# A change to a kernel

A Trainium2 kernel in raw Bass. Each change is traced through the code before it is run; then its result is given, and at the end why.

## The inputs

From the reference program:

~~~python
kernel_name = 'mk_prb_d1_jaxref_r2_d10c29'
_drawn_inputs = setup_inputs
def setup_inputs(seed: int=0):
    np.random.seed(seed)
    _w = jnp.asarray
    def _L0_attn_setup():
        import jax, jax.numpy as jnp
        import numpy as np
        B, S, D, H = (4, 1024, 512, 16)
        HD = D // H
        key = jax.random.key(seed)
        ks = jax.random.split(key, 5)
        s = 1.0 / np.sqrt(D)
        return {'x': jax.random.normal(ks[0], (B, S, D), dtype=jnp.float32), 'W_attn': jax.random.normal(ks[1], (D, 3 * D), dtype=jnp.float32) * s, 'b_attn': jnp.zeros((3 * D,), dtype=jnp.float32), 'W_proj': jax.random.normal(ks[2], (D, D), dtype=jnp.float32) * s, 'b_proj': jnp.zeros((D,), dtype=jnp.float32)}
    _L0_attn_in = _L0_attn_setup()
    def _L0_ffn_setup():
        import jax, jax.numpy as jnp
        import numpy as np
        BLOCK = 16
        _GRID = jnp.array([0.0, 0.5, 1.0, 1.5, 2.0, 3.0, 4.0, 6.0], dtype=jnp.float32)
        _MID = jnp.array([0.25, 0.75, 1.25, 1.75, 2.5, 3.5, 5.0], dtype=jnp.float32)
        def fp4_quant_dequant(x):
            shape = x.shape
            xb = x.reshape(shape[:-1] + (shape[-1] // BLOCK, BLOCK))
            scale = jnp.max(jnp.abs(xb), axis=-1, keepdims=True) / 6.0
            scale = jnp.maximum(scale, jnp.float32(1e-12))
            xn = xb / scale
            idx = jnp.searchsorted(_MID, jnp.abs(xn))
            q = _GRID[idx] * jnp.sign(xn) * scale
            return q.reshape(shape)
        def fp4_linear(x, w):
            xq = fp4_quant_dequant(x)
            wq = fp4_quant_dequant(w)
            return jnp.einsum('bsk,nk->bsn', xq, wq)
        key = jax.random.key(seed)
        k1, k2, k3, k4 = jax.random.split(key, 4)
        H, I = (512, 1408)
        x = jax.random.normal(k1, (4, 2048, H), dtype=jnp.float32)
        w_gate = jax.random.normal(k2, (I, H), dtype=jnp.float32) * 0.02
        w_up = jax.random.normal(k3, (I, H), dtype=jnp.float32) * 0.02
        w_down = jax.random.normal(k4, (H, I), dtype=jnp.float32) * 0.02
        return {'x': x, 'w_gate': w_gate, 'w_up': w_up, 'w_down': w_down}
    _L0_ffn_in = _L0_ffn_setup()
    _d = {'L0_attn_x': _L0_attn_in['x'], 'L0_attn_W_attn': _L0_attn_in['W_attn'], 'L0_attn_b_attn': _L0_attn_in['b_attn'], 'L0_attn_W_proj': _L0_attn_in['W_proj'], 'L0_attn_b_proj': _L0_attn_in['b_proj'], 'L0_ffn_w_gate': _L0_ffn_in['w_gate'], 'L0_ffn_w_up': _L0_ffn_in['w_up'], 'L0_ffn_w_down': _L0_ffn_in['w_down']}
    _x0 = _d['L0_attn_x']
    _d['L0_attn_x'] = jax.random.normal(jax.random.fold_in(jax.random.key(seed), 1), (8, 1024, 512), dtype=_x0.dtype)
    del _x0
    return _d
def setup_inputs(seed=0):
    import zlib
    import numpy as np
    out = dict(_drawn_inputs(seed))
    spreads = {'L0_attn_b_attn': (0.0, 0.1), 'L0_attn_b_proj': (0.0, 0.1)}
    factors = {}
    for name, (base, spread) in spreads.items():
        noise = np.random.default_rng([zlib.crc32(name.encode()), seed]).standard_normal(out[name].shape)
        drawn = base * np.exp(spread * noise) if base else spread * noise
        out[name] = jnp.asarray(drawn.astype(out[name].dtype))
    for name, factor in factors.items():
        out[name] = (out[name] * factor).astype(out[name].dtype)
    return out
~~~

## The kernel

This version passes the check below. Parts that the changes do not touch are left out, as marked.

~~~python
from contextlib import ExitStack
import concourse.bass as bass
from concourse import mybir
P = 128
ALU = mybir.AluOpType
ACT = mybir.ActivationFunctionType
AX = mybir.AxisListType
F32 = mybir.dt.float32
F32R = mybir.dt.float32r
BF16 = mybir.dt.bfloat16
HEADS = 16
EPS = 1e-5
MASKED = -1e30
# ... lines 14 to 21 left out
    def after(self, name, shape, dt=F32):
# ... lines 23 to 32 left out
def attention(nc, ctx, banks, memory, shared, x, w_attn, b_attn, w_proj, b_proj, w_gate, w_up, w_down, qk_scratch, ones_scratch,
              inv_scratch, wp_scratch, acc, wq):
    B, S, D = x.shape
    HD = D // HEADS
    KC = D // P
    ST = S // P
    HG = P // HD
    G = HEADS // HG
    PAIRS = HEADS // 2
    HP = 2 * HD
    QC = 512
    NQ = S // QC
# ... lines 45 to 50 left out
    def parts_of(kt):
        first, parts = kt * P + DIAG, []
        while S - first >= QC - P:
            n = min(QC, S - first)
            parts += [(range(h, h + 1), first, n) for h in range(2)]
            first += n
        if first < S:
            parts.append((range(2), first, S - first))
        return [*parts, (range(2), kt * P, min(DIAG, S - kt * P))]
# ... lines 60 to 62 left out
    ST_RING, SLOTS, XR, RES = 3, 4, 4, 6
# ... lines 64 to 68 left out
    PT_COLS = 2 * P * sum(ST - k for k in range(RINGED - 1))
# ... lines 70 to 100 left out
    AHEAD = 2 * NQ
    QK = [(g, r, c) for c in range(NQ) for g in range(AHEAD // 2) for r in range(2)]
    QK += [(g, r, c) for g in range(AHEAD // 2, G) for r in range(2) for c in range(NQ)]
    GROUP0 = max(i for i, (g, _, _) in enumerate(QK) if g == 0) + 1
# ... lines 105 to 107 left out
    PROJ = [(use.rstrip("0123456789"), int(use.lstrip("TQKV"))) for use in PROJ]
    DENSE = [use for use in PROJ if use[0] != "T"] + [("P", k) for k in range(ST)]
    DN = {use: i for i, use in enumerate(DENSE)}
    ND = len(DENSE)
    assert NQ == 2 and XR == PER and AHEAD == ST - XR and len(QK) == NQK and len(PROJ) == NQK + ST + ST - XR
    assert ND % 2 == 0
    F = w_gate.shape[0]
    FC = F // P
# ... lines 116 to 118 left out
    LEFT = [(UP, FC - 1), *((DOWN, u) for u in range(B - 1, FC))]
    REST = [(0, FC - B + 1, GATE, B - 1), (FC - B + 1, B - 1, UP, B - 1)]
    assert UNITS == B * PER_BATCH + 1 and D == KC * P and PER_BATCH == 4 and len(LEFT) == PER_BATCH + 1
    NB = D // BLK
    sb = memory.after
    def sem(name):
        return ctx.enter_context(nc.semaphore(name))
    norm_stats = sb("norm_stats", [P, B * ST, 2])
    wa = sb("wa", [P, 2, KC, 3 * D], F32R)
    stack01 = sb("stack01", [P, 2, 4, S], F32R)
    left01 = memory.over("left01", [P, 2, 4, S], F32, "stack01")
    arena = sb("arena", [P, 2, KC, S], F32R)
    stage = sb("stage", [P, 2, 2, QC])
    v = sb("v", [P, ST, D])
    pt = sb("pt", [P, PT_COLS])
    mx = sb("mx", [P, P])
    mr = sb("mr", [TILES, 2, P], F32R)
    xs = sb("xs", [P, XR, D])
    yt = sb("yt", [P, G, S])
    yt_low = memory.over("yt_low", [P, G, S], F32R, "yt")
    wp = sb("wp", [P, KC, D])
    row_mask = memory.over("row_mask", [P, S], BF16, "wp")
    bqk = sb("bqk", [P, 2 * G])
    bvc = sb("bvc", [P, KC])
    bp = sb("bp", [P, D])
    st6 = sb("st6", [P, 2, 6])
    mv = sb("mv", [P, ST, 2])
    den = sb("den", [P, 2 * S // P])
    inv = sb("inv", [P, 2 * S // P])
    rob = sb("rob", [P, 4, D])
    ones = sb("ones", [P, HD])
    ident = sb("ident", [P, P])
    identb = sb("identb", [P, P], BF16)
    causal = sb("causal", [P, P], BF16)
    small = sb("small", [P, 3])
    eps, carrier, mhalf = (small[:, i:i + 1] for i in range(3))
    shared.xsc = sb("xsc", [P, 3, D // BLK])
    ps_s = banks.enter_context(nc.psum_tensor("ps_s", [P, S], F32))
    ps_st = banks.enter_context(nc.psum_tensor("ps_st", [P, ST_RING, 512], F32))
    ps_y = banks.enter_context(nc.psum_tensor("ps_y", [P, QC], F32))
# ... lines 159 to 168 stand in the diff
    bn_tile = sem("a_bn_tile")
    var_eps = sem("a_var_eps")
    rstd = sem("a_rstd")
    normed = sem("a_normed")
    kept = sem("a_kept")
    d_full = sem("a_d_full")
    t_full = sem("a_t_full")
    t_hi, t_lo = sem("a_t_hi"), sem("a_t_lo")
    qk_hi, qk_lo = sem("a_qk_hi"), sem("a_qk_lo")
    qk_out = [sem(f"a_qk_out{i}") for i in range(2)]
    v_done = sem("a_v_done")
    stack_in = [sem(f"a_stack_in{i}") for i in range(SLOTS)]
    s_full = sem("a_s_full")
    row_mask_in = sem("a_row_mask_in")
    row_zeroed = sem("a_row_zeroed")
# ... lines 184 to 193 left out
    bias_cols, bias_full, bias_sum = sem("a_bias_cols"), sem("a_bias_full"), sem("a_bias_sum")
# ... lines 195 to 201 left out
    p_hi, p_lo, p_out, p_in = sem("a_p_hi"), sem("a_p_lo"), sem("a_p_out"), sem("a_p_in")
# ... lines 203 to 213 left out
    ONE = 1
    assert ST - RES == 2
    LOOPED = [*x_in, bn_part, bn_tile, var_eps, rstd, normed, kept, d_full, t_full, t_hi, t_lo, qk_hi, qk_lo, *qk_out,
              v_done, *stack_in, s_full, s_max, m_full, m_hi, m_lo, m_in, st_full, st_exp, pv_done, summed_up, first_sums, den_full,
              den_copy, den_in, inverted, last_inverted, inv_out, inv_in, y_div, y_hi, y_lo_first, y_lo_last, p_in, *res_in, o_res, o_sum, *o_out,
              *q_in, q_chain, q_t, q_abs, q_d, q_q, q_full, q_hi, q_lo, *q_out]
    DMA = 16
    LOADS = 7
    def res_tile(k, final):
        i = res_place(k, final)
        return res[:, i] if i < 2 else stage[:, :, :, :].rearrange("p a c n -> p (a c) n")[:, i - 2]
    def res_place(k, final):
        return k % 2 if final else k % RES
    def res_turn(b, k, final):
        if final:
# ... lines 229 to 236 stand in the diff
    SPLIT = G - 1
    def wp_halves(slot):
        return stack01[:, slot].rearrange("p a (c n) -> p (a c) n", n=D)[:, 0:2 * SPLIT]
    yt_high = stack01[:, 1, 0:SPLIT]
    assert G == 4 and D * 2 == S
    OUT_BANKS = 3
    def bank(kind, i):
        if kind == "P":
            return [ps_dense[:, 0], ps_dense[:, 1], ps_s[:, QC:S]][i % OUT_BANKS]
        return ps_dense[:, DN[kind, i] % 2]
# ... lines 247 to 250 left out
        first = (2 * p + h) * HD
# ... lines 252 to 265 left out
    def exps(kt):
        cols = (ST - kt) * P
        a = pt[:, PT0[kt]:PT0[kt] + 2 * cols] if kt < RINGED else tail[:, TAIL0[kt]:TAIL0[kt] + 2 * cols]
# ... lines 269 to 274 left out
        first = (h + 2 * s) * HD
# ... lines 276 to 278 left out
    def scores_bank(p, n):
        if n % 2 == 0:
            return ps_s[:, :]
        return ps_st[:, ST_RING - 1] if p == 0 or (p == 1 and n < AHEAD_OF_ALL) else ps_dense[:, 0]
    def maxima_bank(p):
        return ps_s[:, 0:P] if p == 0 else ps_dense[:, 0, 0:P]
    def y_bank(p):
        return ps_dense[:, 1] if p % 2 == 0 else ps_y[:, :]
# ... lines 287 to 289 left out
    unit_space = [pt[:, i * 5 * D:(i + 1) * 5 * D].rearrange("p (a n) -> p a n", a=5) for i in range(2)]
    unit_scales = [pt[:, 10 * D + i * 3 * NB:10 * D + (i + 1) * 3 * NB].rearrange("p (a n) -> p a n", a=3) for i in range(2)]
# ... lines 292 to 297 left out
        matrix, first = rest
# ... lines 299 to 308 left out
        return (3, 4) if final else (2, 3)
    def filled(eng, b, kind, i):
        eng.wait_ge(d_full, ONE + b * ND + DN[kind, i] + 1)
    def x_bank(t):
        return ps_st[:, t % ST_RING]
    TWOS = [("QK", 8, 0), ("QK", 8, 2), ("QK", 9, 1), ("QK", 10, 0), ("QK", 10, 2), ("QK", 11, 1), ("QK", 12, 0), ("QK", 12, 2)]
    BESIDE = {at: [(0, 2 * i), (0, 2 * i + 1)] for i, at in enumerate(TWOS)}
    BESIDE["QK", 14, 0] = "MAX"
    for i, at in enumerate([("QK", 14, 1), ("QK", 15, 1), ("V", 6, 1)]):
        BESIDE[at] = [(1, 2 * i), (1, 2 * i + 1)]
    assert len(TWOS) * 2 == TILES and AHEAD_OF_ALL >= EARLY + FLAT[:FLAT.index("S0")].count("T")
    NEEDS = {("QK", i): (c + 1) * PER for i, (_, _, c) in enumerate(QK)}
    NEEDS.update({("V", t): t + 1 for t in range(ST)})
    def batches(eng, body):
        with eng.Fori(0, B - 1) as b:
            body(b, False)
        body(B - 1, True)
    def batches_in_line(body):
        for b in range(B):
            body(b, b == B - 1)
    def rest_of(b):
        for first, end, matrix, unit in REST:
            if first <= b < end:
                return matrix, unit - first
    def batches_and_rest_in_line(body):
        for first, end, matrix, unit in REST:
            for b in range(first, end):
                body(b, False, (matrix, unit - first))
        body(B - 1, True, None)
    def batches_and_rest(eng, body):
        for first, end, matrix, unit in REST:
            with eng.Fori(first, end) as b:
                body(b, False, (matrix, unit - first))
        body(B - 1, True, None)
# ... lines 343 to 350 stand in the diff
            sp.sem_inc(s, ONE)
        sp.dma_start(bvc[:, :], b_attn[2 * D:3 * D].rearrange("(g p) -> p g", p=P),
                     allow_slow_non_contiguous=True).then_inc(b_load, DMA)
        sp.dma_start(bqk[:, :], b_attn[0:2 * D].rearrange("(g p) -> p g", p=P),
                     allow_slow_non_contiguous=True).then_inc(b_load, DMA)
        sp.dma_start(bp[:, :], b_proj.unsqueeze(0).to_broadcast([P, D])).then_inc(b_load, DMA)
# ... lines 357 to 363 stand in the diff
        def body(b, final, rest):
            for t in range(XR, ST):
                load_x(b, t)
            def load_unit(i):
                matrix, u = unit_of(b, rest, i)
                space = unit_space[i % 2][:, 0]
                if matrix == DOWN:
                    space = space.rearrange("p (r n) -> p r n", n=P)
                sp.dma_start(space, weights(matrix, u)).then_inc(q_in[i % 2], DMA)
            def store_unit(i):
                matrix, u = unit_of(b, rest, i)
# ... lines 375 to 380 left out
            def stack_loads(p):
# ... lines 382 to 385 left out
                loads.append((stack(p)[KS:KM, 2:4], ones_scratch.unsqueeze(1).to_broadcast([2, 2, S])))
# ... lines 387 to 398 left out
            for i, (g, r, c) in enumerate(QK):
# ... lines 400 to 446 left out
            for p in range(PAIRS):
                if p == PAIRS - 1 and final:
                    sp.wait_ge(s_max, ONE + (b + 1) * PAIRS * TILES)
                    sp.dma_start(wp[:, 0], rows[:, 0]).then_inc(p_load, DMA)
# ... lines 451 to 460 left out
                if p == PAIRS - 3:
# ... lines 462 to 464 left out
                    else:
                        for t in range(XR):
                            load_x(b + 1, t)
                if p == PAIRS - 2 and not final:
                    sp.wait_ge(st_exp, ONE + b * PAIRS * NPARTS + (PAIRS - SLOTS + 1) * NPARTS)
                    for half in range(2):
                        sp.dma_start(wp_halves(0)[:, half * SPLIT:(half + 1) * SPLIT].bitcast(F32),
# ... lines 472 to 485 left out
        batches_and_rest(sp, body)
    def gpsimd(pool):
# ... lines 488 to 495 left out
        for m in (ident, identb):
            pool.affine_select(out=m[:, :], in_=m[:, :], compare_op=ALU.not_equal, fill=1.0,
                               base=0, pattern=[[-1, P]], channel_multiplier=1)
        pool.affine_select(out=causal[:, :], in_=causal[:, :], compare_op=ALU.is_ge, fill=MASKED,
                           base=0, pattern=[[-1, P]], channel_multiplier=1).then_inc(consts, 1)
        pool.wait_ge(consts, 2)
        def inv_std(b, t, n=1):
            pool.wait_ge(bn_tile, ONE + b * ST + t + n)
            var = mv[:, t:t + n, 1]
            nc.gpsimd.tensor_tensor(var, var, eps[:, :].to_broadcast([P, n]), ALU.add).then_inc(var_eps, n)
# ... lines 506 to 511 stand in the diff
        pool.wait_ge(p_lo, 1)
        pool.wait_ge(bias_full, 1)
        pool.memset(row_mask[:, :], 0.0).then_inc(row_zeroed, 1)
        pool.wait_ge(row_zeroed, 1)
        pool.affine_select(out=row_mask[:, S - P:S], in_=row_mask[:, S - P:S], compare_op=ALU.is_ge, fill=MASKED,
                           base=0, pattern=[[-1, P]], channel_multiplier=1).then_inc(row_mask_in, 1)
        def body(b, final):
            for t in range(XR, ST):
                inv_std(b, t)
            def low_of_y(g):
                pool.wait_ge(y_hi, ONE + b * SPLIT * 2 + SPLIT * 2)
                nc.gpsimd.tensor_tensor(yt_low[:, g], yt[:, g], yt_high[:, g].bitcast(F32), ALU.subtract).then_inc(y_lo_last, 1)
            def x_and_bias(t):
                pool.wait_ge(res_in[res_place(t, final)], ONE + res_turn(b, t, final) * DMA)
                nc.gpsimd.tensor_tensor(res_tile(t, final), res_tile(t, final), bp[:, :], ALU.add).then_inc(o_res, 1)
            def sum_up(p, kt):
                pool.wait_ge(st_exp, ONE + b * PAIRS * NPARTS + p * NPARTS + PART0[kt + 1])
                if kt > 1:
                    pool.wait_ge(summed_up, ONE + b * SUMS + SUMS0[p] + kt - 1)
                both = both_sums(p, final)
                cols = slice(kt * P, S)
                if kt == 1:
                    nc.gpsimd.tensor_tensor(both[:, :, cols], exps(0)[:, :, cols], exps(1), ALU.add).then_inc(summed_up, 1)
                else:
                    nc.gpsimd.tensor_tensor(both[:, :, cols], both[:, :, cols], exps(kt), ALU.add).then_inc(summed_up, 1)
            for i in range(2):
                pool.wait_ge(qk_out[i], ONE + b * (NQK // 2) * DMA + (NQK // 2) * DMA)
            for p in range(PAIRS):
                if p == PAIRS - 1 and not final:
                    inv_std(b + 1, 0, XR)
                if summed_in(p, final) is not None:
                    pool.wait_ge(den_full, ONE + b * PAIRS + summed_in(p, final) + 1)
                for kt in SUM_ORDER[:summed(p) - 1]:
                    sum_up(p, kt)
                if p == PAIRS - 1 and not final:
                    low_of_y(SPLIT - 1)
            pool.wait_ge(bias_sum, 1)
            for t in range(ST):
                x_and_bias(t)
        batches(pool, body)
    def vector(dve):
        def stats(b, t):
            dve.wait_ge(x_in[t % XR], ONE + b * (ST // XR) * DMA + (t // XR + 1) * DMA)
            nc.vector.bn_stats(st6[:, t % 2], xs[:, t % XR]).then_inc(bn_part, 1)
            if t == 0:
                dve.wait_ge(kept, ONE + b)
            dve.wait_ge(bn_part, ONE + b * ST + t + 1)
            nc.vector.memset(carrier[:, :], 0.0)
            nc.vector.bn_aggr(mv[:, t], st6[:, t % 2]).then_inc(bn_tile, 1)
        def norm(b, t):
            dve.wait_ge(rstd, ONE + b * ST + t + 1)
            nc.vector.tensor_scalar(xs[:, t % XR], xs[:, t % XR], mv[:, t, 0:1], mv[:, t, 1:2],
                                    ALU.subtract, ALU.mult).then_inc(normed, 1)
        def low_of_x(b, t):
            dve.wait_ge(t_hi, ONE + b * ST + t + 1)
# ... lines 567 to 594 stand in the diff
                dve.wait_ge(s_full, ONE + b * PAIRS * TILES + p * TILES + n + 1)
                keys = (q + 1) * P
                row = scores_bank(p, n)[:, 0:keys]
                nc.vector.tensor_tensor_reduce(row, row, row_mask[:, S - keys:S], -1.0, LARGEST, ALU.add, ALU.min,
                                               mx[:, h * ST + q:h * ST + q + 1]).then_inc(s_max, 1)
            def split_max(p):
                dve.wait_ge(m_full, ONE + b * PAIRS + p + 1)
                dve.wait_ge(m_in, ONE + b * PAIRS * 2 * DMA + p * 2 * DMA)
                nc.vector.tensor_copy(mr[:, 0], maxima_bank(p)[0:TILES, :]).then_inc(m_hi, 1)
                dve.wait_ge(m_hi, ONE + b * PAIRS + p + 1)
                nc.vector.tensor_tensor(mr[:, 1], maxima_bank(p)[0:TILES, :], mr[:, 0].bitcast(F32),
                                        ALU.subtract).then_inc(m_lo, 1)
# ... lines 607 to 620 left out
            def divide(p, halves=(0, 1)):
# ... lines 622 to 627 left out
                for s in halves:
                    rows = slice(s * HP, (s + 1) * HP)
                    nc.vector.tensor_tensor(by_tile(yt[first:first + HP, p // 2])[:, s::2], by_tile(y_bank(p)[rows]),
                                            by_tile(ob[rows, 0]), ALU.mult).then_inc(y_div, 1)
            def low_of_y(g):
                dve.wait_ge(y_hi, ONE + b * SPLIT * 2 + (g + 1) * 2)
                nc.vector.tensor_tensor(yt_low[:, g], yt[:, g], yt_high[:, g].bitcast(F32), ALU.subtract).then_inc(y_lo_first, 1)
            def add(k):
# ... lines 636 to 641 left out
                nc.vector.tensor_tensor(ob[:, k % 2], bank("P", k), res_tile(k, final), ALU.add).then_inc(o_sum, 1)
            def low_of_qk(i):
                g, r, c = QK[i]
                dve.wait_ge(qk_hi, ONE + b * NQK + i + 1)
                nc.vector.scalar_tensor_tensor(out=stage[:, i % 2, 1].bitcast(F32R), in0=bank("QK", i),
                                               scalar=bqk[:, r * G + g:r * G + g + 1],
                                               in1=stage[:, i % 2, 0], op0=ALU.add,
                                               op1=ALU.subtract).then_inc(qk_lo, 1)
            def v_of(t):
                filled(dve, b, "V", t)
                nc.vector.tensor_copy(v[:, t], bank("V", t)).then_inc(v_done, 1)
# ... lines 653 to 668 left out
            def round_unit(i):
# ... lines 670 to 672 left out
                link(n, 5, nc.vector.scalar_tensor_tensor(out=d, in0=a, scalar=1.5 * ROUND, in1=t, op0=ALU.max, op1=ALU.add))
                nc.vector.scalar_tensor_tensor(out=d, in0=a, scalar=1.5 * ROUND, in1=d, op0=ALU.max,
                                               op1=ALU.subtract).then_inc(q_d, 1)
                dve.wait_ge(q_d, ONE + n + 1)
                nc.vector.tensor_tensor(in_blocks(t), in_blocks(d), wide(sc[:, 1]), ALU.mult).then_inc(q_q, 1)
            def low_of_unit(i):
# ... lines 679 to 681 left out
                nc.vector.tensor_tensor(unit_space[i % 2][:, 4].bitcast(F32R), ps_y[:, :], unit_space[i % 2][:, 3],
                                        ALU.subtract).then_inc(q_lo, 1)
# ... lines 684 to 686 left out
            aside = {("QK", 0): [(stats, b, 4)], ("QK", 1): [(norm, b, 4), (stats, b, 5)],
                     ("QK", 2): [(norm, b, 5), (stats, b, 6)], ("QK", 3): [(norm, b, 6), (stats, b, 7)],
                     ("V", 0): [(norm, b, 7), (keep,)]}
            for use in PROJ:
                kind, i = use
                for third in range(2):
                    if BESIDE.get((*use, third)) == "MAX":
                        split_max(0)
                    else:
                        for tile in BESIDE.get((*use, third), ()):
                            row_max(*tile)
                last = list(BESIDE.get((*use, 2), ()))
                if last:
                    row_max(*last.pop(0))
# ... lines 701 to 706 stand in the diff
                    scale_unit(0)
                if use == ("QK", 4):
                    round_unit(0)
                if use == ("QK", 5):
                    scale_unit(1)
                if use == ("V", 3):
                    round_unit(1)
                if use == ("V", 4):
                    low_of_unit(0)
                if use == ("V", 5):
                    low_of_unit(1)
                if final:
                    if use == ("QK", 7):
                        scale_unit(2)
                    if use == ("QK", 8):
                        round_unit(2)
                    if use == ("QK", 10):
                        low_of_unit(2)
            due = 0
            for p in range(PAIRS):
                for step in VECTOR_STEPS.split():
# ... lines 728 to 734 left out
                    elif step == "INV":
# ... lines 736 to 739 left out
                        if p == PAIRS - 1 and not final:
                            for g in range(1, SPLIT - 1):
                                low_of_y(g)
                            for t in range(XR):
# ... lines 744 to 746 left out
                    elif step == "MAX":
                        if p + 1 < PAIRS:
                            split_max(p + 1)
                        if p == PAIRS - 2 and not final:
                            for t in range(XR):
# ... lines 752 to 757 left out
            if not final:
                for t in range(XR - 1):
                    low_of_x(b + 1, t)
# ... lines 761 to 763 left out
            for k in range(ST):
                add(k)
                if k == 0 and not final:
                    low_of_x(b + 1, XR - 1)
                if k == 0:
                    scale_unit(one)
                if k == 1:
                    round_unit(one)
                if k == 2:
                    scale_unit(two)
                if k == 3:
                    round_unit(two)
                if k == 4:
                    low_of_unit(one)
# ... lines 778 to 792 stand in the diff
        def body(b, final, rest):
            def high_of_y(n):
                g, cols = n // 2, slice(n % 2 * QC, (n % 2 + 1) * QC)
                act.wait_ge(y_div, ONE + b * PAIRS * 2 + (g + 1) * 4)
                nc.scalar.activation(yt_high[:, g, cols], yt[:, g, cols], ACT.Copy).then_inc(y_hi, 1)
            def magnitudes(i):
                n = turn(b, i)
                act.wait_ge(q_t, ONE + n + 1)
                nc.scalar.activation(unit_space[i % 2][:, 2], unit_space[i % 2][:, 1], ACT.Abs, scale=ROUND).then_inc(q_abs, 1)
            def high_of_unit(i):
                n = turn(b, i)
                act.wait_ge(q_out[i % 2], ONE + slot_turns(b, i) * 2 * DMA)
                act.wait_ge(q_full, ONE + n + 1)
                nc.scalar.activation(unit_space[i % 2][:, 3].bitcast(F32R), ps_y[:, :], ACT.Copy).then_inc(q_hi, 1)
# ... lines 807 to 811 left out
            for kind, i in PROJ:
                if (kind, i) == ("QK", 4):
                    magnitudes(0)
                if (kind, i) == ("QK", 6):
# ... lines 816 to 818 left out
                if (kind, i) == ("QK", 5) and b == 0:
                    act.wait_ge(p_lo, 1)
                    for half in range(2):
                        act.dma_start(wp_scratch[half],
                                      wp_halves(1)[:, half * SPLIT:(half + 1) * SPLIT].bitcast(F32)).then_inc(p_out, DMA)
                if (kind, i) == ("QK", 8) and final:
                    magnitudes(2)
                if (kind, i) == ("QK", 10) and final:
# ... lines 827 to 829 left out
                if kind != "QK":
                    continue
                g, r, _ = QK[i]
                act.wait_ge(qk_out[i % 2], ONE + b * (NQK // 2) * DMA + (i // 2) * DMA)
                filled(act, b, "QK", i)
                nc.scalar.activation(stage[:, i % 2, 0].bitcast(F32R), bank("QK", i), ACT.Identity,
# ... lines 836 to 847 left out
            for p in range(PAIRS):
                for kt in range(ST):
# ... lines 850 to 856 left out
                    if kt == RINGED:
# ... lines 858 to 865 left out
                        nc.scalar.activation(both_sums(p, final)[:, :, 0:P], exps(0)[:, :, 0:P], ACT.Copy).then_inc(first_sums, 1)
                    for i, (heads, q, n) in enumerate(PARTS[kt]):
                        w = p * NPARTS + PART0[kt] + i
                        act.wait_ge(st_full, ONE + b * PAIRS * NPARTS + w + 1)
                        if len(heads) == 1:
                            nc.scalar.activation(exps(kt)[:, heads[0], q - kt * P:q - kt * P + n], ps_st[:, w % ST_RING, 0:n],
                                                 ACT.Exp, scale=SCALE).then_inc(st_exp, 1)
                        else:
                            nc.scalar.activation(exps(kt)[:, :, q - kt * P:q - kt * P + n],
                                                 ps_st[:, w % ST_RING, 0:2 * n].rearrange("p (h n) -> p h n", h=2),
                                                 ACT.Exp, scale=SCALE).then_inc(st_exp, 1)
                    if p == PAIRS - 2 and kt < (SPLIT - 1) * 2 and not final:
# ... lines 878 to 883 left out
            else:
                for n in range((SPLIT - 1) * 2, SPLIT * 2):
# ... lines 886 to 889 left out
            if not final:
                for t in range(XR):
# ... lines 892 to 909 left out
            if final:
                store_unit(b, rest, two)
        batches_and_rest_in_line(body)
    def tensor(pe):
        pe.wait_ge(consts, 2)
        def transpose_x(b, t):
            pe.wait_ge(t_lo, ONE + b * ST + max(t - ST_RING + 1, 0))
            pe.wait_ge(normed, ONE + b * ST + t + 1)
            for k in range(KC):
                last = nc.tensor.transpose(x_bank(t)[:, k * P:(k + 1) * P], xs[:, t % XR, k * P:(k + 1) * P],
                                           ident[:, :])
# ... lines 921 to 931 stand in the diff
                if kind == "P" and i >= OUT_BANKS:
                    pe.wait_ge(o_sum, ONE + b * ST + i - OUT_BANKS + 1)
                    return
                if kind == "P" and i == OUT_BANKS - 1:
                    pe.wait_ge(s_max, ONE + (b + 1) * PAIRS * TILES)
                    return
                n = DN[kind, i] - 2
                if n < 0:
                    if b:
                        pe.wait_ge(o_sum, ONE + (b - 1) * ST + ST + n + 1)
                    return
                k, j = DENSE[n]
                s, per = {"QK": (qk_lo, NQK), "V": (v_done, ST)}[k]
                pe.wait_ge(s, ONE + b * per + j + 1)
            def beside(use, third):
                tiles = BESIDE.get((*use, third), ())
# ... lines 948 to 952 left out
            def split_product(use, left, right):
                terms = [(k, lh, rh) for k in range(KC) for lh, rh in ((0, 0), (0, 1), (1, 0))]
                for n, (k, lh, rh) in enumerate(terms):
                    if n in (len(terms) // 3, 2 * len(terms) // 3):
                        beside(use, n * 3 // len(terms) - 1)
                    last = nc.tensor.matmul(bank(*use), left(lh, k), right(rh, k), start=n == 0, stop=n == len(terms) - 1)
                last.then_inc(d_full, 1)
                beside(use, 2)
# ... lines 961 to 982 left out
            def transpose_unit(i):
# ... lines 984 to 986 left out
                for k in range(KC):
                    last = nc.tensor.transpose(ps_y[:, k * P:(k + 1) * P], unit_space[i % 2][:, 1, k * P:(k + 1) * P],
                                               ident[:, :])
                last.then_inc(q_full, 1)
            def transposed_scores(p, kt, i):
# ... lines 992 to 995 left out
                if w == ST_RING - 1:
                    pe.wait_ge(s_max, ONE + b * PAIRS * TILES + TILES + AHEAD_OF_ALL)
                pe.wait_ge(st_exp, ONE + b * PAIRS * NPARTS + max(w - ST_RING + 1, 0))
                diagonal = q == kt * P
                for j, h in enumerate(heads):
                    last = nc.tensor.matmul(ps_st[:, w % ST_RING, j * n:(j + 1) * n], stack(p)[0:KM, 2 + h, kt * P:(kt + 1) * P],
# ... lines 1002 to 1004 left out
            def mask_transposed(p, kt, i):
                heads, _, n = PARTS[kt][i]
                w = p * NPARTS + PART0[kt] + i
                if len(heads) == 1:
                    nc.tensor.matmul(ps_st[:, w % ST_RING, 0:P], causal[:, :], identb[:, :], start=False,
                                     stop=True).then_inc(st_full, 1)
                else:
                    nc.tensor.matmul(ps_st[:, w % ST_RING, 0:2 * n].rearrange("p (h n) -> p h n", h=2)[:, :, 0:P], causal[:, :],
# ... lines 1013 to 1036 left out
                    for s in range(2):
                        if parity_tiles(kt, s) >= ST:
                            continue
                        for h in range(2):
                            last = nc.tensor.matmul(by_tile(den_bank(p)[y_rows(h, s), y_cols(kt, s)]), ones[:, :],
                                                    exps_of_parity(kt, h, s), start=False, stop=kt == ST - 2 + s)
                last.then_inc(den_full, 1)
            split = 0
            for use in PROJ:
                kind, i = use
                if kind == "T":
# ... lines 1048 to 1053 stand in the diff
                if kind == "QK":
                    g, r, c = QK[i]
                    split_product(use, lambda l, k: wa[:, l, k, r * D + g * P:r * D + (g + 1) * P],
                                  lambda l, k: arena[:, l, k, c * QC:(c + 1) * QC])
                else:
                    split_product(use, lambda l, k: arena[:, l, k, i * P:(i + 1) * P],
                                  lambda l, k: wa[:, l, k, 2 * D:3 * D])
                if use == ("V", 3):
                    transpose_unit(0)
                if use == ("V", 5):
                    transpose_unit(1)
                if use == ("QK", 9) and final:
                    transpose_unit(2)
            due = 0
            for p in range(PAIRS):
                for u in range(ST):
                    for step in STEPS[u].split():
                        if step[0] == "S":
# ... lines 1072 to 1093 left out
            if not final:
                for t in range(XR - 1):
# ... lines 1096 to 1098 left out
            def output(k, groups):
                rows = slice(OUT[k] * P, (OUT[k] + 1) * P)
                for g in groups:
                    terms = [(yt[:, g, rows], wp[:, g])]
                    if not final and g < SPLIT:
                        high, low = yt_high[:, g, rows], yt_low[:, g, rows]
                        terms = [(high, wp_halves(0)[:, g]), (high, wp_halves(0)[:, SPLIT + g]), (low, wp_halves(0)[:, g])]
                    for i, (left, right) in enumerate(terms):
                        last = nc.tensor.matmul(bank("P", k), left, right, start=g == 0 and i == 0,
                                                stop=g == G - 1 and i == len(terms) - 1)
# ... lines 1109 to 1111 left out
            if final:
                pe.wait_ge(p_load, 2 * DMA)
            else:
                pe.wait_ge(p_in, ONE + (b + 1) * 2 * DMA)
                pe.wait_ge(y_lo_first, ONE + (b + 1) * (SPLIT - 1))
# ... lines 1117 to 1123 left out
            for k in range(ST):
# ... lines 1125 to 1129 left out
                if k == 0 and not final:
                    transpose_x(b + 1, XR - 1)
# ... lines 1132 to 1134 left out
        batches_in_line(body)
    def all_quantised(eng):
        for i in range(2):
            eng.wait_ge(q_out[i], ONE + (UNITS + 1 - i) // 2 * 2 * DMA)
    def all_added(eng):
        for i in range(2):
            eng.wait_ge(o_out[i], ONE + B * (ST // 2) * DMA)
    def projected(eng):
        eng.wait_ge(o_sum, ONE + B * ST)
    def last_bank_read(eng):
        eng.wait_ge(o_sum, ONE + (B - 1) * ST + ST - OUT_BANKS + 1)
    def x_read(eng):
        eng.wait_ge(t_lo, ONE + B * ST)
# ... lines 1148 to 1152 left out
def feed_forward(nc, ctx, memory, shared, x, F, acc, wq, out):
    N, D = x.shape
    KC, FC = D // P, F // P
# ... lines 1156 to 1160 left out
    DMA = 16
    def sem(name):
        return ctx.enter_context(nc.semaphore(name))
    over = memory.over
    wgu = over("wgu", [P, 2, 2 * FC, D], F32R, "wa")
    wd = over("wd", [P, 2, FC, D], F32R, "arena", 2 * 2 * FC * D * 4 - 2 * KC * 3 * D * 4 - 2 * 4 * 2 * D * 4)
    xqt = over("xqt", [P, 2, KC, P], F32R, "v", 3 * D * 2 * 4)
    xt = over("xt", [P, D], F32, "xs")
    xq = over("xq", [P, D], F32, "xs", D * 4)
    xa = over("xa", [P, D], F32, "xs", 2 * D * 4)
    xd = over("xd", [P, D], F32, "xs", 3 * D * 4)
    h = over("h", [P, F], F32, "pt")
    ht = over("ht", [P, F], F32, "pt", F * 4)
    ha = over("ha", [P, F], F32, "pt", 2 * F * 4)
    hd = over("hd", [P, F], F32, "pt", 3 * F * 4)
    hs = over("hs", [P, 3, F // BLK], F32, "pt", 4 * F * 4)
    hqt = over("hqt", [P, 2, FC, P], F32R, "yt")
    at = over("at", [P, D], F32, "yt", 2 * FC * P * 4)
    ot = over("ot", [P, D], F32, "yt", 2 * FC * P * 4 + D * 4)
    silu = over("silu", [P, 3, 512], F32, "wp")
# ... lines 1181 to 1183 left out
    ps_o = ctx.enter_context(nc.psum_tensor("f_ps_o", [P, D], F32))
# ... lines 1185 to 1203 left out
    def quantise(chain, base, src, t, d, a, sc, scaled, absed, abs_value, done, free=lambda: None,
                 aside=lambda: None):
        step = [0]
        def link(ins):
            step[0] += 1
            ins.then_inc(chain, 1)
            nc.vector.wait_ge(chain, base + step[0])
# ... lines 1211 to 1218 left out
        link(nc.vector.scalar_tensor_tensor(out=d, in0=a, scalar=1.5 * ROUND, in1=t, op0=ALU.max, op1=ALU.add))
        nc.vector.scalar_tensor_tensor(out=d, in0=a, scalar=1.5 * ROUND, in1=d, op0=ALU.max,
                                       op1=ALU.subtract).then_inc(done[0], 1)
# ... lines 1222 to 1230 left out
        half, first, units = PIECES[p]
# ... lines 1232 to 1234 left out
    def sync(sp):
# ... lines 1236 to 1250 left out
        with sp.Fori(4, NT) as t:
# ... lines 1252 to 1267 left out
    def quantise_x(dve, t):
# ... lines 1269 to 1271 left out
        nc.vector.tensor_scalar(xd[:, :], xt[:, :], norm_stats[:, bass.ds(t, 1), 0], norm_stats[:, bass.ds(t, 1), 1],
                                ALU.subtract, ALU.mult).then_inc(x_n, 1)
# ... lines 1274 to 1276 left out
    def low_of_x(dve, t):
        dve.wait_ge(xt_hi, t + 1)
        nc.vector.tensor_tensor(xqt[:, 1], ps[:, 2, 0].rearrange("p (k n) -> p k n", k=KC),
                                xqt[:, 0].bitcast(F32), ALU.subtract).then_inc(xt_lo, 1)
    def vector(dve):
# ... lines 1282 to 1295 left out
        def low_of_h(t, n):
# ... lines 1297 to 1299 left out
            nc.vector.tensor_tensor(hqt[:, 1, f:f + k], slot, hqt[:, 0, f:f + k].bitcast(F32),
                                    ALU.subtract).then_inc(ht_lo, 1)
        def add(t):
# ... lines 1303 to 1306 left out
            nc.vector.tensor_tensor(ot[:, :], ps_o[:, :], at[:, :], ALU.add).then_inc(o_add, 1)
        def step(t, first=False, second=False, last=False):
# ... lines 1309 to 1315 left out
            if not first and not second:
                add(t - 2)
# ... lines 1318 to 1320 left out
            if not last:
# ... lines 1322 to 1324 left out
                low_of_x(dve, t + 1)
        step(0, first=True)
        step(1, second=True)
        with dve.Fori(2, NT - 1) as t:
# ... lines 1329 to 1333 left out
        quantise_last_h(1, lambda: add(NT - 2))
        low_of_h(NT - 1, 0)
        low_of_h(NT - 1, 1)
        add(NT - 1)
    shared.quantise_first = lambda dve: quantise_x(dve, 0)
    shared.low_of_first = lambda dve: low_of_x(dve, 0)
# ... lines 1340 to 1342 left out
    def high_of_x(act, t):
        act.wait_ge(xt_full, t + 1)
        nc.scalar.activation(xqt[:, 0], ps[:, 2, 0].rearrange("p (k n) -> p k n", k=KC), ACT.Copy).then_inc(xt_hi, 1)
    shared.abs_first = lambda act: abs_x(act, 0)
    shared.high_of_first = lambda act: high_of_x(act, 0)
    def scalar(act):
# ... lines 1349 to 1355 left out
        def high_of_h(t, n):
# ... lines 1357 to 1359 left out
            nc.scalar.activation(hqt[:, 0, f:f + k], slot, ACT.Copy).then_inc(ht_hi, 1)
        def step(t, first=False, last=False):
# ... lines 1362 to 1375 left out
        step(0, first=True)
        with act.Fori(1, NT - 1) as t:
# ... lines 1378 to 1385 left out
    def transpose_x(pe, t):
        pe.wait_ge(x_q, t + 1)
        for k in range(KC):
# ... lines 1389 to 1391 left out
    def tensor(pe):
# ... lines 1393 to 1397 left out
        def gate_up(t, c):
            f, n = CH[c]
            for gu in range(2):
                terms = [(k, a, b) for k in range(KC) for a, b in ((0, 0), (0, 1), (1, 0))]
# ... lines 1402 to 1415 left out
        def step(t, first=False, second=False, last=False):
# ... lines 1417 to 1441 left out
        step(0, first=True)
        step(1, second=True)
        with pe.Fori(2, NT - 1) as t:
# ... lines 1445 to 1453 left out
def layer(nc, x, w_attn, b_attn, w_proj, b_proj, w_gate, w_up, w_down, out):
    B, S, D = x.shape
    groups = D // P
    with ExitStack() as ctx:
        qk_scratch = nc.dram_tensor("qk_scratch", (2, 2, groups, P, S), F32).ap()
        ones_scratch = nc.dram_tensor("ones_scratch", (2, S), F32).ap()
        inv_scratch = nc.dram_tensor("inv_scratch", (2, S), F32).ap()
        wp_scratch = nc.dram_tensor("wp_scratch", (2, P, groups - 1, D), F32).ap()
        acc = nc.dram_tensor("acc_scratch", (B, S, D), F32).ap()
        wq = nc.dram_tensor("wq_scratch", (2, P, 3 * (w_gate.shape[0] // P), D), F32).ap()
        flat = "b s d -> (b s) d"
        memory, shared = Memory(nc), Shared()
        with ExitStack() as banks:
            attend = attention(nc, ctx, banks, memory, shared, x, w_attn, b_attn, w_proj, b_proj, w_gate, w_up, w_down,
# ... lines 1468 to 1507 left out
~~~

## The check

Each version is built for the chip and then run in the instruction-level simulator with its race detector on. The run must end, and the outputs must be finite and agree with the reference within bounds. A version can fail by a data race, a semaphore race, a deadlock, NaN or inf, wrong values, a read of memory that it has not written, or a refusal by the build. The simulator fills memory that was never written with NaN and refuses most reads of bytes that still belong to an earlier tile. The race detector takes semaphore waits and drains, with what follows from them, as order. Queue order serves between TensorE's matmuls and transposes, except in the row-tile case below; on another engine it does not order a compute instruction's write after an earlier compute instruction's read, whatever the distance. It also counts as data races, when nothing orders them, two engines on one PSUM bank and 32-partition quadrant, reads included; two matmuls from different row tiles of one tiling mode into one bank and quadrant; and two Pool instructions in which different Q7 cores both read or both write the same 16 partitions, the cores being counted from each operand's start partition. A wait on an engine's compute instruction covers its earlier compute instructions. Most reads of SBUF or PSUM bytes last written under another tensor's name are refused, padding included.

## Change 1, to the kernel above

~~~diff
--- before.py
+++ after.py
@@ -159,10 +159,11 @@
     ps_dense = banks.enter_context(nc.psum_tensor("ps_dense", [P, 2, 512], F32))
     zeroed = sem("a_zeroed")
     consts = sem("a_consts")
-    w_load = [sem(f"a_w_load{i}") for i in range(KC)]
+    W_PIECES = 3
+    w_load = [sem(f"a_w_load{i}") for i in range(W_PIECES)]
     b_load = sem("a_b_load")
     p_load = sem("a_p_load")
-    w_hi, w_lo = sem("a_w_hi"), sem("a_w_lo")
+    w_hi, w_lo, w_lo_last = sem("a_w_hi"), sem("a_w_lo"), sem("a_w_lo_last")
     ones_out = sem("a_ones_out")
     x_in = [sem(f"a_x_in{i}") for i in range(XR)]
     bn_part = sem("a_bn_part")
@@ -229,8 +230,16 @@
             return b * 2 + k // 2 + 1
         return b * 2 + k // RES + 1 if k % RES < 2 else b + 1
     LOADS_AFTER = {GROUP0 - 1: LOADS, 6: 1, 7: 1, 8: 1, 9: 1, 10: 2, 11: 1}
-    def w_stage(k):
-        return pt[:, k * 3 * D:(k + 1) * 3 * D]
+    HALF = D // 2
+    def w_piece(a, i):
+        if i == 1:
+            return a[:, :, 2 * D:3 * D].rearrange("p k (r n) -> p k r n", r=2)
+        first = 0 if i == 0 else HALF
+        return a[:, :, 0:2 * D].rearrange("p k (r n) -> p k r n", r=2)[:, :, :, first:first + HALF]
+    def w_stage(i):
+        if i == 1:
+            return yt[:, :, P:P + D].rearrange("p k (r n) -> p k r n", r=2)
+        return v[:, i * 2:i * 2 + KC].rearrange("p k (r n) -> p k r n", r=2)
     def stack(p):
         s = p % SLOTS
         return stack01[:, s] if s < 2 else arena[:, s - 2]
@@ -343,8 +352,10 @@
     def sync(sp):
         for t in range(XR):
             sp.dma_start(xs[:, t], x[0, t * P:(t + 1) * P, :]).then_inc(x_in[t], DMA)
-        for k in range(KC):
-            sp.dma_start(w_stage(k), w_attn[k * P:(k + 1) * P, :]).then_inc(w_load[k], DMA)
+        w_rows = w_attn.rearrange("(k p) n -> p k n", p=P)
+        for i in range(W_PIECES):
+            for k in range(KC):
+                sp.dma_start(w_stage(i)[:, k], w_piece(w_rows, i)[:, k]).then_inc(w_load[i], DMA)
         rows = w_proj.rearrange("(k p) n -> p k n", p=P)
         sp.dma_start(wp[:, :, :], rows).then_inc(p_load, DMA)
         for s in LOOPED:
@@ -357,7 +368,6 @@
         sp.wait_ge(consts, 1)
         sp.dma_start(ones_scratch.rearrange("o (t n) -> (o t) n", n=HD), ones[0:2 * S // HD, :]).then_inc(ones_out, DMA)
         sp.wait_ge(ones_out, DMA)
-        sp.wait_ge(w_lo, KC)
         def load_x(b, t):
             sp.wait_ge(t_hi, ONE + b * ST + max(t - XR + 1, 0))
             sp.dma_start(xs[:, t % XR], x[b, t * P:(t + 1) * P, :]).then_inc(x_in[t % XR], DMA)
@@ -506,6 +516,10 @@
             pool.wait_ge(var_eps, ONE + b * ST + t + n)
             nc.gpsimd.tensor_tensor(var, var, mhalf[:, :].to_broadcast([P, n]), ALU.pow).then_inc(rstd, n)
         inv_std(0, 0, XR)
+        pool.wait_ge(w_hi, W_PIECES)
+        for k in range(KC):
+            nc.gpsimd.tensor_tensor(w_piece(wa[:, 1], 2)[:, k], w_stage(2)[:, k], w_piece(wa[:, 0], 2)[:, k].bitcast(F32),
+                                    ALU.subtract).then_inc(w_lo_last, 1)
         pool.wait_ge(p_hi, 1)
         nc.gpsimd.tensor_tensor(wp_halves(1)[:, SPLIT:], wp[:, 0:SPLIT], wp_halves(1)[:, 0:SPLIT].bitcast(F32),
                                 ALU.subtract).then_inc(p_lo, 1)
@@ -567,28 +581,23 @@
             cols = slice(t * P, (t + 1) * P)
             nc.vector.tensor_tensor(arena[:, 1, :, cols], x_bank(t).rearrange("p (k n) -> p k n", k=KC),
                                     arena[:, 0, :, cols].bitcast(F32), ALU.subtract).then_inc(t_lo, 1)
-        def low_of_w(k):
-            dve.wait_ge(w_hi, k + 1)
-            nc.vector.tensor_tensor(wa[:, 1, k], w_stage(k), wa[:, 0, k].bitcast(F32), ALU.subtract).then_inc(w_lo, 1)
+        def low_of_w(i):
+            dve.wait_ge(w_hi, i + 1)
+            for k in range(KC):
+                nc.vector.tensor_tensor(w_piece(wa[:, 1], i)[:, k], w_stage(i)[:, k], w_piece(wa[:, 0], i)[:, k].bitcast(F32),
+                                        ALU.subtract).then_inc(w_lo, 1)
         for t in range(XR):
             stats(0, t)
-        for k in range(2):
-            low_of_w(k)
         for t in range(XR):
             norm(0, t)
-        low_of_w(2)
+        low_of_w(0)
+        for t in range(XR):
+            low_of_x(0, t)
+        low_of_w(1)
         dve.wait_ge(b_load, 3 * DMA)
         dve.wait_ge(consts, 2)
         for k in range(KC):
             nc.vector.tensor_scalar(yt[:, k, 0:P], ident[:, :], 0.0, bvc[:, k:k + 1], ALU.mult, ALU.add).then_inc(bias_cols, 1)
-        for t in range(2):
-            low_of_x(0, t)
-        low_of_w(3)
-        for t in range(2, XR):
-            low_of_x(0, t)
-        dve.wait_ge(bias_full, 1)
-        nc.vector.tensor_tensor(bp[:, :], ps_y[:, :], bp[:, :], ALU.add).then_inc(bias_sum, 1)
-        dve.wait_ge(row_mask_in, 1)
         def body(b, final):
             def row_max(p, n):
                 h, q = TILE[n]
@@ -701,6 +710,10 @@
                 {"T": lambda t: low_of_x(b, t), "QK": low_of_qk, "V": v_of}[kind](i)
                 for tile in last:
                     row_max(*tile)
+                if use == ("QK", 6) and b == 0:
+                    dve.wait_ge(bias_full, 1)
+                    nc.vector.tensor_tensor(bp[:, :], ps_st[:, ST_RING - 1], bp[:, :], ALU.add).then_inc(bias_sum, 1)
+                    dve.wait_ge(row_mask_in, 1)
                 for step, *args in aside.get(use, []):
                     step(*args)
                 if use == ("V", 2):
@@ -778,15 +791,18 @@
             low_of_unit(two)
         batches_in_line(body)
     def scalar(act):
-        for k in range(KC):
-            act.wait_ge(w_load[k], DMA)
-            nc.scalar.activation(wa[:, 0, k], w_stage(k), ACT.Copy).then_inc(w_hi, 1)
+        def high_of_w(i):
+            act.wait_ge(w_load[i], KC * DMA)
+            nc.scalar.activation(w_piece(wa[:, 0], i), w_stage(i), ACT.Copy).then_inc(w_hi, 1)
+        high_of_w(0)
         def high_of_x(b, t):
             act.wait_ge(t_full, ONE + b * ST + t + 1)
             nc.scalar.activation(arena[:, 0, :, t * P:(t + 1) * P],
                                  x_bank(t).rearrange("p (k n) -> p k n", k=KC), ACT.Copy).then_inc(t_hi, 1)
         for t in range(XR):
             high_of_x(0, t)
+        for i in range(1, W_PIECES):
+            high_of_w(i)
         act.wait_ge(p_load, DMA)
         nc.scalar.activation(wp_halves(1)[:, 0:SPLIT], wp[:, 0:SPLIT], ACT.Copy).then_inc(p_hi, 1)
         act.wait_ge(b_load, 3 * DMA)
@@ -921,11 +937,13 @@
             last.then_inc(t_full, 1)
         for t in range(XR):
             transpose_x(0, t)
-        pe.wait_ge(p_load, DMA)
-        for k in range(KC):
-            pe.wait_ge(bias_cols, k + 1)
-            last = nc.tensor.matmul(ps_y[:, :], yt[:, k, 0:P], wp[:, k, :], start=k == 0, stop=k == KC - 1)
-        last.then_inc(bias_full, 1)
+        def bias_of_v():
+            pe.wait_ge(t_lo, ONE + ST)
+            pe.wait_ge(p_load, DMA)
+            for k in range(KC):
+                pe.wait_ge(bias_cols, k + 1)
+                last = nc.tensor.matmul(ps_st[:, ST_RING - 1], yt[:, k, 0:P], wp[:, k, :], start=k == 0, stop=k == KC - 1)
+            last.then_inc(bias_full, 1)
         pe.wait_ge(w_lo, KC)
         def body(b, final):
             def emptied(kind, i):
@@ -1048,6 +1066,11 @@
                     transpose_x(b, i)
                     continue
                 emptied(*use)
+                if b == 0 and use == ("V", 0):
+                    pe.wait_ge(w_lo, 2 * KC)
+                if b == 0 and use == ("QK", 4):
+                    bias_of_v()
+                    pe.wait_ge(w_lo_last, KC)
                 if NEEDS[use] > split:
                     split = NEEDS[use]
                     pe.wait_ge(t_lo, ONE + b * ST + split)
~~~

### Trace

1. The hunks, in order.
 - Semaphores: `w_load` goes from 4 to 3, and `w_lo_last` is new.
 - `w_piece`/`w_stage`: three column pieces of W_attn, staged in `v[:, 0:4]`, `yt[:, :, 128:640]` and `v[:, 4:8]` instead of `pt`.
 - `sync`: 12 loads instead of 4, and `sp.wait_ge(w_lo, KC)` is removed.
 - `gpsimd`: makes the low part of piece 2 and counts `w_lo_last`.
 - `vector`: low parts of pieces 0 and 1 in the preamble. The bias sum and the `row_mask_in` wait move behind ("QK", 6) of batch 0, and the sum reads `ps_st` bank 2 instead of `ps_y`.
 - `scalar`: piece 0 before the x tiles, pieces 1 and 2 after them.
 - `tensor`: the bias matmuls move to ("QK", 4) into `ps_st[:, 2]`, with new waits at ("V", 0) and ("QK", 4).

2. Shapes, with D=512, KC=4, S=1024. Piece 0 is columns 0:256 and 512:768. Piece 2 is 256:512 and 768:1024. Piece 1 is 1024:1536. Together they cover all 1536 columns once. Every piece is [128,4,2,256]. `v[:, 0:4]` and `v[:, 4:8]` are [128,4,512], split to the same form, and `yt[:, :, 128:640]` also matches. ScalarE takes partition plus three free dimensions in SBUF. The subtracts are [128,2,256], and GpSimd touches SBUF only. Each DMA has 256-element contiguous rows and 128 partitions. The views are legal.

3. Load counts. Each `w_load[i]` receives four DMAs of 16, which is 64, and the wait is `KC * DMA` = 64, the full total. No partial count is used, so the Trainium skill's warning about two DMAs sharing one semaphore does not bite.

4. Can a matmul read weights too early? `QK` with AHEAD=4 begins (0,0,0),(0,1,0),(1,0,0),(1,1,0),(0,0,1),(0,1,1),(1,0,1),(1,1,1). Indices 0..7 use g 0 and 1, columns 0:256 of each r, so piece 0. `pe.wait_ge(w_lo, KC)` is met by the four DVE subtracts of piece 0, which follow `w_hi` 1. V needs piece 1, and `pe.wait_ge(w_lo, 2 * KC)` stands at ("V", 0). QK 8 and later need piece 2. `pe.wait_ge(w_lo_last, KC)` stands at ("QK", 4), and Pool starts only after `w_hi` 3. Closed for uses in index order.

5. Staging bytes in `v`. `v_of(0)` writes `v[:, 0]`, which ScalarE and VectorE read earlier. VectorE queue order does not order a write after a read. The chain is `low_of_w` -> `w_lo` 4 -> PE -> `d_full` -> `filled(dve, b, "V", t)`. The ScalarE read lies behind `w_hi`, which `low_of_w` waited for. For `v[:, 4:8]` the readers are ScalarE and Pool, closed by `w_lo_last` at ("QK", 4), provided V 4 follows it. `round_unit(0)` sits at ("QK", 4) and `low_of_unit(0)` at ("V", 4), and rounding must precede the low part, so V 4 is later.

6. Staging bytes in `yt`. The bias columns take `yt[:, k, 0:P]` and the stage starts at column P, so they are disjoint. Later `divide` writes `yt`. The stage reads are behind `w_lo` 8, the bias reads behind `bias_full`, and both are in the history of the score matmuls. The stage and the bias columns are written and read under the name `yt`.

7. The removed SP wait protected `pt`, where unit loads land. Nothing stages in `pt` now. `load_x(0, 4)` waits `t_hi` >= 2, meaning x tile 0 is transposed and copied. The transpose read `xs[:, 0]` after `normed`. Closed.

8. Preamble progress. ScalarE: piece 0, x tiles 0..3, pieces 1 and 2, `p_hi`. VectorE: stats, norm, `low_of_w(0)` (needs `w_hi` 1), `low_of_x` 0..3, `low_of_w(1)` (needs `w_hi` 2). PE transpose 3 waits `t_lo` >= 1+1, from `low_of_x(0, 0)`, which needs only `t_hi` and `low_of_w(0)`. Pool needs `w_hi` 3, then `p_hi`. No cycle.

9. Progress in the body. PE at QK 4 waits `t_lo` >= 9. QK 4 has c=1 and `NEEDS` = 8, the same bound, so the wait adds nothing. `bias_cols` comes from the VectorE preamble. ScalarE at QK 5 waits `p_lo`, from Pool, needing `p_hi` only. VectorE after QK 6 waits `bias_full`, issued before QK 4's product, then `row_mask_in`. Pool gives the latter after `p_lo` and `bias_full`. `row_mask` overwrites `wp` only after the bias matmuls read it. The first `row_max` is beside QK 8, after the mask wait. No cycle.

10. Bank of the bias. `x_bank(t)` is t % 3, so bank 2 held tiles 2 and 5. `t_lo` >= 9 covers both readers, since `low_of_x` waits `t_hi`. No T tile remains in batch 0, so the bank is free when written. `start=k == 0` clears the bank's bits with no other group open there. The read follows `bias_full`.

11. What overwrites bank 2 next? Tile (0,1) has n odd and p=0, so it writes `ps_st[:, 2]` beside ("QK", 8) at third 0. Is the bias read ordered before it? `emptied("QK", 8)` waits for the dense product two places earlier. If that is QK 7 or a V after QK 6, the VectorE signal covers the bias sum. If the order were QK 6, QK 7, QK 8 with no V between, the wait would be on QK 6's `qk_lo`, before the bias sum, and nothing printed would close it.

12. The order string behind `PROJ` and the waits inside `beside` are left out. Printed bounds: V 3 is after QK 5 (`round_unit(1)` follows `scale_unit(1)`). V 4 precedes QK 7, because `scale_unit(2)` reuses unit space 0, freed after `low_of_unit(0)`. V 6 carries the scores of pair 1 after QK 15. So V 3 and V 4 fall between QK 4 and QK 7, and V 5 is near. Such interleaving makes a V between QK 6 and QK 8 likely, though it is not proven.

13. Other neighbours. `ps_y` loses its bias use, so `transpose_unit(0)` has one hazard fewer. Pool's `x_and_bias` still waits `bias_sum`. `bp` was loaded behind `b_load` 3*16, which the VectorE preamble awaited. The values are unchanged: hi is the F32R copy, lo is the difference from the same stage.

14. Weighing. Coverage, counts, staging lifetimes and progress close. The riskiest new access is the bias read of `ps_st[:, 2]` against score tile (0,1). It is closed by the wait in `emptied("QK", 8)` if a V product lies between QK 6 and QK 8. Otherwise it would be a data race on that bank. The forecast is a pass.

Verdict before the run: it passes the check (chance of passing: 77 in 100).

### Result

The version deadlocked.

~~~text
DeadlockException: Deadlock detected!
simulate(): machine quiescent with 51 timeline(s) still parked — deadlock:
  core 0 I-11826: parked on SemWait { wait: SyncWait { sync_type: semaphore, id: 119, ant_name: Some("a_normed"), wait_mode: sem_ge_imm, wait_value: Some(6), wait_reg: None }, receive_overhead_ns: 29 }
  core 0 I-1445:
~~~

## Trying a fix

`I-11826` is parked on `a_normed` at 6. `transpose_x(0, 4)` asks for that value, `ONE + 0 + 4 + 1`; `I-1445` is cut off. The fifth normalisation is VectorE's `norm(b, 4)`, which waits for `rstd` 6. Pool supplies it by `inv_std(b, 4)` in its body, but first stands in its preamble at `pool.wait_ge(bias_full, 1)`. The change moved those matmuls into `bias_of_v` at ("QK", 4), behind `pe.wait_ge(t_lo, ONE + ST)`, which needs x tiles 4 to 7 and so `inv_std` of all four. That closes the cycle; step 8 stops before this wait. Pool must compute batch 0's tiles 4 to 7 before `bias_full`. Its body is emitted in a `Fori`, so the loop is rotated: batch 0 in the preamble, batch b + 1 at the end of body b. Later batches keep their instruction order, and the bias stays late.

~~~diff
--- before.py
+++ after.py
@@ -525,4 +525,6 @@
                                 ALU.subtract).then_inc(p_lo, 1)
         pool.wait_ge(p_lo, 1)
+        for t in range(XR, ST):
+            inv_std(0, t)
         pool.wait_ge(bias_full, 1)
         pool.memset(row_mask[:, :], 0.0).then_inc(row_zeroed, 1)
@@ -531,6 +533,4 @@
                            base=0, pattern=[[-1, P]], channel_multiplier=1).then_inc(row_mask_in, 1)
         def body(b, final):
-            for t in range(XR, ST):
-                inv_std(b, t)
             def low_of_y(g):
                 pool.wait_ge(y_hi, ONE + b * SPLIT * 2 + SPLIT * 2)
@@ -563,4 +563,7 @@
             for t in range(ST):
                 x_and_bias(t)
+            if not final:
+                for t in range(XR, ST):
+                    inv_std(b + 1, t)
         batches(pool, body)
     def vector(dve):
~~~

Pool now reaches `inv_std(0, 4)` after `p_lo`, which needs only ScalarE's preamble, and the four calls need only `bn_tile`, counted by VectorE before ("QK", 4). `bias_full` and `row_mask_in` can then follow. Each batch still gets one `inv_std` per tile, so counts stay equal. The remaining risk is a fault the deadlock hid, chiefly the bias read of `ps_st` bank 2 against score tile (0, 1), ordered if a V product likely lies between ("QK", 6) and ("QK", 8). Chance of passing: 82 in 100.

The patched version failed with a data race.

~~~text
PsumBankConflict: PSUM bank conflict (core 0): PE WRITE(ps_st) and the earlier DVE READ(ps_st) both use PSUM bank 4, partitions 0-31, and nothing orders them: the earlier instruction is DVE instruction #85 and engine PE is only synchronized with DVE instructions through #84. Two engines may not access one 2048-byte PSUM bank within the same 32-partition quadrant at the same time, reads included and whether or not their bytes overlap (here partitions 0-127 on DVE and 0-127 on PE): the bank is one single-ported RAM per partition and the hardware does not arbitrate. On trn2 the NEFF runs to completion and NRT reports TRAINIUM_NC_ERROR_TYPE_PSUM_COLLISION (NRT_EXEC_COMPLETED_WITH_ERR, code 1004), a colliding read can return corrupted data and a colliding Activation or DVE write is mostly dropped; measured for every pairing of a PE write, an Activation read or write and a DVE read or write in one block, clean across quadrants and across banks. Order the two with a semaphore wait, or put them on different banks. (neuron-cc's scheduler fences such pairs, in a pass concourse does not run; Ti
~~~

### A second try, on top of the first

The first fault is gone: the run passes `transpose_x(0, 4)`, and a race it hid shows. PSUM bank 4 is `ps_st[:, 2]`, behind the two banks of `ps_s`. VectorE #85 must be the bias sum that change 1 placed behind ("QK", 6); PE knows only #84, likely `low_of_qk(6)`, the `qk_lo` that `emptied("QK", 8)` awaits if no V product lies between. PE's write is likely score tile (0, 1), which `scores_bank` puts in `ps_st[:, ST_RING - 1]` beside ("QK", 8). Step 11 gave this case; step 12 judged a V likely. PE lacks a wait for `bias_sum` before that tile. At ("QK", 8) of batch 0 it stands before all tiles in `BESIDE`, while at ("QK", 7) it would hold PE sooner than needed. Moving the sum before `low_of_qk(6)` would rest on the left-out order.

~~~diff
--- before.py
+++ after.py
@@ -1075,4 +1075,6 @@
                     bias_of_v()
                     pe.wait_ge(w_lo_last, KC)
+                if b == 0 and use == ("QK", 8):
+                    pe.wait_ge(bias_sum, 1)
                 if NEEDS[use] > split:
                     split = NEEDS[use]
~~~

`bias_sum` counts the bias sum itself, so PE's score tiles follow its read of `ps_st` bank 2. No cycle arises: VectorE reaches the sum after ("QK", 6) and `bias_full`, both issued by PE before ("QK", 8), and increments before it waits for `row_mask_in`. The semaphore is raised once and the wait stands in batch 0 only. What remains is a further hidden fault among the moved pieces; their staging and `row_mask` chains recount as ordered. Chance of passing: 88 in 100.

The patched version passed the check.

The run confirms that both faults are gone; the patched version was not run on a chip. The patch cures them and keeps the whole change. The `bias_sum` wait holds all of ("QK", 8), although only the score tile beside it needs the order, so that overlap is given up. Both forecasts touched left-out order: the first called a V product between likely, and the second run refuted it. The second try named its instructions by inference.

## Why change 1 failed

Each engine passes its waits in program order; this comes from the code and the message. Before the change the bias matmuls stood in the PE preamble, ahead of tile 4. A chip would hang too (not run): the Trainium skill's hang page names an unsatisfiable set of semaphore waits. The check's rule on banks decides the race: two engines on one bank and quadrant need order, reads included. The bias formerly lay in `ps_y`.

The trace in hindsight. Step 8 failed: "Pool needs `w_hi` 3, then `p_hi`. No cycle." It never asked what Pool still owed behind its next waits. Step 9 named `bias_full` only as a VectorE wait and, on Pool, as a condition of `row_mask_in`, and again wrote "No cycle". Step 14 counted progress among the things that close. That the `t_lo` wait "adds nothing" on PE is right, yet the increment moved behind it changed what Pool depends on.

Step 11's question about score tile (0,1) was sound, and the second run answered it: the race was there. Step 12 placed V 3 and V 4 before QK 7, which does not by itself put a V between QK 6 and QK 8, so its "likely" had weak support and the first try's forecast inherited it. The patched version orders the pair with `pe.wait_ge(bias_sum, 1)` instead of relying on the left-out sequence.

To carry over. When a change moves a semaphore increment later on one engine, list every engine that waits on it and what each must still produce behind that wait. Then check that nothing ahead of the moved increment needs those products, directly or through another engine.
